# A change to a kernel

A Trainium2 kernel in raw Bass. Each change is traced through the code before it is run; then its result is given, and at the end why.

## The inputs

From the reference program:

~~~python
kernel_name = 'mk_decoder_preln_d2_seqx_r8_7d9336'
~~~

The reference program's inputs, by name, type and shape:

~~~text
x: float32 [4, 256, 256]
itok_BxS_13_99985: int32 [4, 256]
ctx_2048: float32 [4, 256, 256]
L0_attn_w_qkv: float32 [256, 768]
L0_attn_w_out: float32 [256, 256]
L0_attn_decay_param: float32 [16]
L0_ffn_W_up: float32 [1024, 256]
L0_ffn_b_up: float32 [1024]
L0_ffn_W_down: float32 [128, 1024]
L0_ffn_b_down: float32 [128]
L0_ffn_W_q: float32 [1024, 128]
L0_ffn_keys: float32 [8, 45, 2, 64]
L0_ffn_down_embed: float32 [2048, 128]
L0_ffn_up_embed: float32 [2048, 256]
L1_attn_conv_w: float32 [3, 256, 192]
L1_attn_conv_b: float32 [192]
L1_attn_wq: float32 [64, 8, 64]
L1_attn_bq: float32 [8, 64]
L1_attn_wk: float32 [64, 8, 64]
L1_attn_bk: float32 [8, 64]
L1_attn_wv: float32 [64, 8, 64]
L1_attn_bv: float32 [8, 64]
L1_attn_wo: float32 [8, 64, 64]
L1_attn_bo: float32 [64]
L1_attn_proj_w: float32 [64, 256]
L1_attn_proj_b: float32 [256]
L1_xattn_Wq: float32 [256, 256]
L1_xattn_bq: float32 [256]
L1_xattn_Wkv: float32 [256, 512]
L1_xattn_bkv: float32 [512]
L1_xattn_Wp: float32 [256, 256]
L1_xattn_bp: float32 [256]
L1_ffn_gate_w: float32 [16, 256]
L1_ffn_bias: float32 [16]
L1_ffn_shared_w1: float32 [176, 256]
L1_ffn_shared_w3: float32 [176, 256]
L1_ffn_shared_w2: float32 [256, 176]
L1_ffn_w1: float32 [16, 176, 256]
L1_ffn_w3: float32 [16, 176, 256]
L1_ffn_w2: float32 [16, 256, 176]
~~~

## The kernel

This version passes the check below. Parts that the changes do not touch are left out, as marked.

~~~python
from contextlib import ExitStack
import numpy as np
import concourse.bass as bass
from concourse import mybir
F32 = mybir.dt.float32
BF16 = mybir.dt.bfloat16
I32 = mybir.dt.int32
I16 = mybir.dt.int16
U32 = mybir.dt.uint32
ALU = mybir.AluOpType
ACT = mybir.ActivationFunctionType
AX = mybir.AxisListType
P = 128
B, T, D = 4, 256, 256
N = B * T
NT = N // P
DC = D // P
HALF = 512
# ... lines 19 to 25 left out
        self.engine, self.semaphore, self.count = engine, semaphore, 0
    def on(self, engine):
        self.engine = engine
# ... lines 29 to 34 left out
    def sb(name, shape, dt=F32):
        return ctx.enter_context(nc.sbuf_tensor(prefix + name, shape, dt))
    def ps(name, shape, dt=F32):
        return ctx.enter_context(nc.psum_tensor(prefix + name, shape, dt))
    def sem(name):
        return ctx.enter_context(nc.semaphore(prefix + name))
# ... lines 41 to 75 left out
def norm_vector(nc, eng, ln, x, chain):
    eng.wait_ge(ln.rstd_ready, ln.norms + 1)
    for t in range(NT):
        nc.vector.tensor_scalar(ln.xn[:, t, :], x[:, t, :], ln.mv[:, t, 0:1], ln.rstd[:, t:t + 1],
                                ALU.subtract, ALU.mult).then_inc(ln.normed, 1)
# ... lines 81 to 91 left out
def norm_scalar(nc, act, ln, place):
    for t in range(NT):
        act.wait_ge(ln.turned_ready, ln.tiles + t + 1)
        nc.scalar.copy(place(t), ln.turned[:, t % 2, 0:D].rearrange("p (c n) -> p c n", c=DC)).then_inc(ln.copied, 1)
def start_stage(nc, x, ident, x_dram):
    with ExitStack() as ctx:
        sb, ps, sem = scope(nc, ctx, "st_")
# ... lines 99 to 115 left out
def linear_attention(nc, sh, i):
    x, xT, ident = sh.x, sh.xT, sh.ident
    with ExitStack() as ctx:
        sb, ps, sem = scope(nc, ctx, "a0_")
# ... lines 120 to 151 left out
        def _(pool):
# ... lines 153 to 169 left out
            for c in range(DC):
                pool.wait_ge(scanned, c + 1)
                nc.gpsimd.tensor_tensor(kv[:, c, :], q[:, c, :], run_kv[:, c, :], ALU.mult).then_inc(qkv_ready, 1)
            norm_pool(nc, pool, ln, ln.norms + 1)
        @block.tensor
        def _(pe):
# ... lines 176 to 197 left out
            for t in range(NT):
                h, n = divmod(t, HALF // P)
# ... lines 200 to 235 left out
        def _(dve):
# ... lines 237 to 250 left out
            for c in range(DC):
                last = nc.vector.tensor_scalar(gain[:, c, :], gain[:, c, :], decay[:, c:c + 1], None, ALU.mult)
            chain.step(last)
            n = 0
            for i, (c, kind, h) in enumerate(groups):
                at = slice(h * HALF, (h + 1) * HALF)
                if kind == VALUE:
                    dve.wait_ge(projected, i + 1)
                    dve.wait_ge(phi_done, n)
                    nc.vector.tensor_tensor(kv[:, c, at], proj[:, i % 4, :], k[:, c, at], ALU.mult).then_inc(kv_done, 1)
# ... lines 261 to 265 left out
                if kind == QUERY and h == NH - 1:
                    dve.wait_ge(kv_done, NH * (c + 1))
                    dve.wait_ge(phi_done, n)
                    nc.vector.tensor_tensor_scan(run_k[:, c, :], gain[:, c, :], k[:, c, :], 0.0, ALU.mult, ALU.add)
                    chain.step(nc.vector.tensor_tensor_scan(run_kv[:, c, :], gain[:, c, :], kv[:, c, :], 0.0,
                                                            ALU.mult, ALU.add))
                    dve.sem_inc(scanned, 1)
                    nc.vector.tensor_tensor(k[:, c, :], q[:, c, :], run_k[:, c, :], ALU.mult).then_inc(qk_ready, 1)
# ... lines 274 to 278 left out
            for h in range(NH):
                for c in range(DC):
                    at = slice(h * HALF, (h + 1) * HALF)
                    dve.wait_ge(spread_ready, h * DC + c + 1)
                    nc.vector.tensor_tensor(q[:, c, at], proj[:, h * DC + c, :], kv[:, c, at], ALU.mult).then_inc(heads_ready, 1)
# ... lines 284 to 288 left out
EXPERTS_T = 4
PER_EXPERT = 12500 // EXPERTS_T
def load_tokens(sp, sh, i):
    sp.dma_start(sh.ids[:, :], i["ids"].broadcast_to([P, N])).then_inc(sh.tokens_loaded, 16)
    sp.dma_start(sh.ctxT[:, :, :], i["ctxT"]).then_inc(sh.tokens_loaded, 16)
def token_experts(nc, sh, i):
    x, xT, ident, ctxT = sh.x, sh.xT, sh.ident, sh.ctxT
    with ExitStack() as ctx:
        sb, ps, sem = scope(nc, ctx, "m0_")
# ... lines 298 to 300 left out
        own = sb("own", [P, EXPERTS_T, DC, N])
# ... lines 302 to 314 left out
        def _(pool):
            for e in range(EXPERTS_T):
                pool.wait_ge(masks_ready, e + 1)
                pool.wait_ge(ln.copied, ln.tiles + NT)
                for c in range(DC):
                    last = nc.gpsimd.tensor_tensor(own[:, e, c, :], xT[:, c, :], mask[:, e, :], ALU.mult)
# ... lines 321 to 323 left out
        def _(pe):
            norm_tensor(nc, pe, ln, ident)
            pe.wait_ge(loaded, 32)
            for i, (e, f, h) in enumerate(groups):
# ... lines 328 to 330 left out
                for d in range(DC):
                    last = nc.tensor.matmul(up[:, i % 4, :], ctxT[:, d, e * D + f * P:e * D + (f + 1) * P],
                                            own[:, e, d, h * HALF:(h + 1) * HALF], start=(d == 0), stop=(d == DC - 1))
# ... lines 334 to 351 left out
        def _(dve):
# ... lines 353 to 356 left out
            for e in range(EXPERTS_T):
# ... lines 358 to 361 left out
                else:
                    chain.step(nc.vector.tensor_scalar(mask[:, e, :], idf[:, :], float(e * PER_EXPERT), None, ALU.is_ge))
                    nc.vector.scalar_tensor_tensor(mask[:, e, :], idf[:, :], float((e + 1) * PER_EXPERT), mask[:, e, :],
                                                   ALU.is_lt, ALU.mult).then_inc(masks_ready, 1)
            for i, (e, f, h) in enumerate(groups):
                at = slice(h * HALF, (h + 1) * HALF)
                dve.wait_ge(silu_ready, i + 1)
                nc.vector.tensor_tensor(hid[:, e, f, at], up[:, i % 4, :], hid[:, e, f, at], ALU.mult).then_inc(hid_ready, 1)
# ... lines 370 to 387 left out
    sb, ps, sem = scope(nc, ctx, "r0_")
# ... lines 389 to 395 left out
    sb, ps, sem = scope(nc, ctx, "p0_")
# ... lines 397 to 411 left out
        sb, ps, sem = scope(nc, ctx, "r1_")
# ... lines 413 to 480 left out
def weigh_experts(nc, sh, r):
    x, ident = sh.x, sh.ident
    with ExitStack() as ctx:
        sb, ps, sem = scope(nc, ctx, "r2_")
# ... lines 485 to 507 left out
        def _(pool):
            for u in range(UNITS):
                t, h = divmod(u, HEADS_R)
# ... lines 511 to 516 left out
                nc.gpsimd.tensor_tensor(sums[u % SUMS].rearrange("p (a b) -> p a b", b=KEYS),
                                        a.broadcast_to([P, KEYS, KEYS]), b.broadcast_to([P, KEYS, KEYS]),
# ... lines 519 to 521 left out
        def _(pe):
# ... lines 523 to 548 left out
            for u in range(UNITS):
                t, h = divmod(u, HEADS_R)
# ... lines 551 to 564 left out
        def _(act):
# ... lines 566 to 574 left out
            def exps(g):
                for u in range(BATCH * g, BATCH * (g + 1)):
                    t, h = divmod(u, HEADS_R)
# ... lines 578 to 608 left out
        def _(dve):
            chain = sh.chain.on(dve)
            def choose(t):
# ... lines 612 to 617 left out
                a = best[:, 0, :, :].rearrange("p h (a o) -> p h a o", o=1).broadcast_to([P, HEADS_R, TOP, TOP])
                b = best[:, 1, :, :].rearrange("p h (o b) -> p h o b", o=1).broadcast_to([P, HEADS_R, TOP, TOP])
# ... lines 620 to 625 left out
                nc.vector.tensor_scalar(neg_max[:, t % 2, :], kept[:, t % 2, :, 0], -1.0, None, ALU.mult)
                top = kept[:, t % 2, :, 0:1].broadcast_to([P, HEADS_R, TOP])
# ... lines 628 to 633 left out
            def mask(u):
                t, h = divmod(u, HEADS_R)
                dve.wait_ge(exp_done, u + 1)
                nc.vector.scalar_tensor_tensor(w[:, u % RING, :], sums[u % SUMS], kept[:, t % 2, h, TOP - 1:TOP],
                                               w[:, u % RING, :], ALU.is_ge, ALU.mult).then_inc(masked, 1)
            def weigh(u):
                t, h = divmod(u, HEADS_R)
# ... lines 641 to 644 left out
                nc.vector.scalar_tensor_tensor(w[:, u % RING, :], w[:, u % RING, :], scale[:, t % 2, h:h + 1],
                                               z[:, :, :].rearrange("p a b -> p (a b)")[:, 0:PAIRS],
                                               ALU.mult, ALU.mult).then_inc(weighted, 1)
# ... lines 648 to 653 left out
            for u in range(UNITS):
                t, h = divmod(u, HEADS_R)
# ... lines 656 to 666 left out
HEADS_B = 8
# ... lines 668 to 674 left out
        sb, ps, sem = scope(nc, ctx, "b0_")
# ... lines 676 to 686 left out
def convolve(nc, sh, s, i):
    x, ident = sh.x, sh.ident
    with ExitStack() as ctx:
        sb, ps, sem = scope(nc, ctx, "b1_")
# ... lines 691 to 727 left out
        def _(pe):
# ... lines 729 to 732 left out
            for part, m in ((0, 2 * WIDTH), (1, WIDTH)):
                for h in range(NH):
                    for n in range(TAPS * DC):
                        j, d = divmod(n, DC)
# ... lines 737 to 742 left out
            for h in range(NH):
                pe.wait_ge(conv_taken, h + 1)
                for c in range(CB):
                    for which in range(2):
                        if n >= 2:
                            pe.wait_ge(heads_taken, n - 1)
                        at = slice(which * WIDTH, (which + 1) * WIDTH)
# ... lines 750 to 764 left out
        def _(dve):
# ... lines 766 to 777 left out
            for h in range(NH):
                for c in range(CB):
                    for dst, bias, scale in ((s.qh, b_q, HD_B ** -0.5), (s.kh, b_k, 1.0)):
                        dve.wait_ge(heads_ready, n + 1)
                        nc.vector.tensor_scalar(dst[:, c, h * HALF:(h + 1) * HALF], acc[:, 4 + n % 2, :], bias[:, c:c + 1],
                                                scale, ALU.add, ALU.mult).then_inc(heads_taken, 1)
                        n += 1
def attend_in_blocks(nc, sh, s):
    x, ident = sh.x, sh.ident
    with ExitStack() as ctx:
        sb, ps, sem = scope(nc, ctx, "b2_")
        p = sb("p", [P, 2, HEADS_B, P])
        pT = sb("pT", [P, 2, HEADS_B, P])
        row_max, row_sum = sb("row_max", [P, 2, HEADS_B]), sb("row_sum", [P, 2, HEADS_B])
        heads_out, joined = sb("heads_out", [P, 2, WIDE_B]), sb("joined", [WIDTH + 1, 2, P])
        scores = ps("scores", [P, 2, 2, HALF])
        turned = ps("turned", [P, 2, HALF])
        mixed = ps("mixed", [P, 1, HALF])
        out = ps("out", [P, 1, HALF])
        ones_ready = sem("ones_ready")
        scored, masked, shifted, exp_done, sum_ready, probs_ready = (
            sem("scored"), sem("masked"), sem("shifted"), sem("exp_done"), sem("sum_ready"), sem("probs_ready"))
# ... lines 800 to 805 left out
        def _(pool):
            nc.gpsimd.memset(joined[WIDTH:WIDTH + 1, :, :], 1.0).then_inc(ones_ready, 1)
            pool.wait_ge(ones_ready, 1)
            for t in range(NT):
                pool.wait_ge(sum_ready, t + 1)
                nc.gpsimd.tensor_tensor(p[:, t % 2, :, :], p[:, t % 2, :, :],
                                        row_sum[:, t % 2, :].rearrange("p (h o) -> p h o", o=1).broadcast_to([P, HEADS_B, P]),
                                        ALU.mult).then_inc(probs_ready, 1)
            norm_pool(nc, pool, sh.ln, sh.ln.norms + 1)
        @block.tensor
        def _(pe):
            def score(t):
                if t >= 2:
                    pe.wait_ge(masked, t - 1)
                for h in range(HEADS_B):
                    c, j = divmod(h, 2)
                    at = slice(j * HD_B, (j + 1) * HD_B)
                    last = nc.tensor.matmul(scores[:, t % 2, j, c * P:(c + 1) * P], s.qh[at, c, t * P:(t + 1) * P],
                                            s.kh[at, c, t * P:(t + 1) * P], start=True, stop=True)
                last.then_inc(scored, 1)
# ... lines 826 to 834 left out
            def mix(t):
# ... lines 836 to 838 left out
                for h in range(HEADS_B):
                    c, j = divmod(h, 2)
                    last = nc.tensor.matmul(mixed[j * HD_B:(j + 1) * HD_B, 0, c * P:(c + 1) * P],
                                            s.vh[:, t, h * HD_B:(h + 1) * HD_B], pT[:, t % 2, j * CB + c, :],
# ... lines 843 to 869 left out
        def _(act):
# ... lines 871 to 875 left out
            for t in range(NT):
                act.wait_ge(turned_ready, t + 1)
                nc.scalar.copy(pT[:, t % 2, :, :].rearrange("p h n -> p (h n)"),
                               turned[:, :, :].rearrange("p a b -> p (a b)")).then_inc(turned_copied, 1)
                act.wait_ge(mixed_ready, t + 1)
                nc.scalar.copy(heads_out[:, t % 2, :], mixed[:, 0, :]).then_inc(mixed_copied, 1)
# ... lines 882 to 884 left out
        def _(dve):
            chain = sh.chain.on(dve)
            def prepare(t):
                dve.wait_ge(scored, t + 1)
                if t >= 2:
                    dve.wait_ge(turned_ready, t - 1)
                nc.vector.tensor_tensor(p[:, t % 2, :, :], scores[:, t % 2, :, :].rearrange("p j (c n) -> p (j c) n", n=P),
                                        s.mask[:, :].rearrange("p (o n) -> p o n", o=1).broadcast_to([P, HEADS_B, P]),
# ... lines 893 to 895 left out
                nc.vector.tensor_tensor(p[:, t % 2, :, :], p[:, t % 2, :, :],
                                        row_max[:, t % 2, :].rearrange("p (h o) -> p h o", o=1).broadcast_to([P, HEADS_B, P]),
                                        ALU.subtract).then_inc(shifted, 1)
            def sums(t):
                dve.wait_ge(exp_done, t + 1)
                chain.step(nc.vector.tensor_reduce(row_sum[:, t % 2, :], p[:, t % 2, :, :], AX.X, ALU.add))
                nc.vector.reciprocal(row_sum[:, t % 2, :], row_sum[:, t % 2, :]).then_inc(sum_ready, 1)
# ... lines 903 to 922 left out
HEADS_C = 16
HD_C = D // HEADS_C
PARTS = 4
# ... lines 926 to 928 left out
WC = HEADS_C * PARTS * HD_C // P
def context_weights(nc, ctx, sh):
    sb, ps, sem = scope(nc, ctx, "cw_")
# ... lines 932 to 937 left out
def cross_attention(nc, sh, i):
    with ExitStack() as ctx:
        sb, ps, sem = scope(nc, ctx, "c0_")
        s = Buffers()
        s.qT = sb("qT", [P, WC, N], BF16)
        s.kT = sb("kT", [P, WC, N], BF16)
        s.v = sb("v", [P, NT, D], BF16)
        s.q_scale = sb("q_scale", [P, NT, HEADS_C])
# ... lines 946 to 952 left out
def quantise(nc, sh, s, i):
    x, xT, ident, ctxT = sh.x, sh.xT, sh.ident, sh.ctxT
    with ExitStack() as ctx:
        sb, ps, sem = scope(nc, ctx, "c1_")
# ... lines 957 to 962 left out
        scale, inverse = sb("scale", [P, NT, HEADS_C]), sb("inverse", [P, NT, HEADS_C])
        q_inverse = sb("q_inverse", [P, NT, HEADS_C])
        v_inverse = sb("v_inverse", [P, DC])
        parts = sb("parts", [P, NT, HEADS_C, PARTS, HD_C], BF16)
# ... lines 967 to 988 left out
        def _(pe):
            pe.wait_ge(sh.context_loaded, CONTEXT_LOADS)
            pe.wait_ge(zeroed, 3)
            for n in range(2 * NT):
# ... lines 993 to 1003 left out
                if n < NT and n % 2 == 1:
                    g = n // 2
                    c, h = divmod(g, NH)
# ... lines 1007 to 1013 left out
            for split, src in ((k_split, parts), (v_rounded, vTb), (q_split, parts)):
                for t in range(NT) if src is not vTb else range(2):
# ... lines 1016 to 1018 left out
                    for c in range(WC):
                        if src is vTb:
                            m, d = divmod(4 * DC * t + c, DC)
# ... lines 1022 to 1028 left out
        def _(act):
            act.wait_ge(sh.context_loaded, CONTEXT_LOADS)
            rows_done = 0
            def take_row(n):
                act.wait_ge(rows_ready, n + 1)
                if n < NT:
                    nc.scalar.copy(k[:, n, :], rowb[:, n % 2, 0:D]).then_inc(rows_taken, 1)
                else:
                    nc.scalar.activation(q[:, n - NT, :], rowb[:, n % 2, 0:D], ACT.Copy, scale=HD_C ** -0.5).then_inc(rows_taken, 1)
            for n in range(NT):
                take_row(n)
                if n % 2 == 1:
                    g = n // 2
                    c, h = divmod(g, NH)
                    act.wait_ge(cols_ready, g + 1)
                    nc.scalar.activation(vT[:, c, h * HALF:(h + 1) * HALF], colb[:, g % 2, :], ACT.Identity,
                                         bias=b_v[:, c:c + 1]).then_inc(cols_taken, 1)
            norm_scalar(nc, act, ln, lambda t: xT[:, :, t * P:(t + 1) * P])
            for n in range(NT, 2 * NT):
                take_row(n)
            n = 0
            for dst in (s.kT, s.v, s.qT):
                for t in range(NT) if dst is not s.v else range(2):
                    act.wait_ge(turned_ready, n + 1)
                    src = turnedb[:, n % 2, :]
                    if dst is s.v:
                        nc.scalar.copy(s.v[:, 4 * t:4 * t + 4, :].rearrange("p m n -> p (m n)"), src).then_inc(turned_copied, 1)
                    else:
                        nc.scalar.copy(dst[:, :, t * P:(t + 1) * P], src.rearrange("p (c n) -> p c n", n=P)).then_inc(turned_copied, 1)
                    n += 1
        @block.vector
        def _(dve):
            chain = sh.chain.on(dve)
            norm_vector(nc, dve, ln, x, chain)
            def heads(a, at):
                return a[:, at, :].rearrange("p t (h d) -> p (t h) d", d=HD_C)
            def spread(a, at):
                return a[:, at, :].rearrange("p t (h o) -> p (t h) o", o=1).broadcast_to([P, HT * HEADS_C, HD_C])
            def scales(a, at, scale_out, inverse_out):
                chain.step(nc.vector.tensor_reduce(scale_out[:, at, :].rearrange("p t h -> p (t h)"), heads(a, at), AX.X, ALU.max,
                                                   apply_absolute_value=True))
                chain.step(nc.vector.tensor_scalar(scale_out[:, at, :], scale_out[:, at, :], 1.0 / LEVELS, SCALE_LEAST,
                                                   ALU.mult, ALU.max))
                chain.step(nc.vector.reciprocal(inverse_out[:, at, :], scale_out[:, at, :]))
            def integers(a, at, inverse_out):
                chain.step(nc.vector.tensor_tensor(heads(a, at), heads(a, at), spread(inverse_out, at), ALU.mult))
                chain.step(nc.vector.tensor_scalar(a[:, at, :], a[:, at, :], ROUND, ROUND, ALU.add, ALU.subtract))
                chain.step(nc.vector.tensor_scalar(a[:, at, :], a[:, at, :], LEVELS, -LEVELS, ALU.min, ALU.max))
            def part(at, r):
                return parts[:, at, :, r, :].rearrange("p t h d -> p (t h) d")
            dve.wait_ge(zeroed, 1)
            for half in range(NT // HT):
                at = slice(half * HT, (half + 1) * HT)
                dve.wait_ge(rows_taken, (half + 1) * HT)
                scales(k, at, scale, inverse)
                integers(k, at, inverse)
                chain.step(nc.vector.tensor_tensor(heads(k, at), heads(k, at), spread(scale, at), ALU.mult))
                chain.step(nc.vector.tensor_copy(part(at, 0), heads(k, at)))
                chain.step(nc.vector.tensor_tensor(heads(k, at), heads(k, at), part(at, 0), ALU.subtract))
                chain.step(nc.vector.tensor_copy(part(at, 1), heads(k, at)))
                nc.vector.tensor_tensor(part(at, 2), heads(k, at), part(at, 1), ALU.subtract).then_inc(k_split, 1)
            dve.wait_ge(cols_taken, DC * NH)
            chain.step(nc.vector.tensor_reduce(s.v_scale[:, :], vT[:, :, :], AX.X, ALU.max, apply_absolute_value=True))
            chain.step(nc.vector.tensor_scalar(s.v_scale[:, :], s.v_scale[:, :], 1.0 / LEVELS, SCALE_LEAST, ALU.mult, ALU.max))
            chain.step(nc.vector.reciprocal(v_inverse[:, :], s.v_scale[:, :]))
            for c in range(DC):
                last = nc.vector.tensor_scalar(vT[:, c, :], vT[:, c, :], v_inverse[:, c:c + 1], ROUND, ALU.mult, ALU.add)
            chain.step(last)
            chain.step(nc.vector.tensor_scalar(vT[:, :, :], vT[:, :, :], ROUND, None, ALU.subtract))
            nc.vector.tensor_scalar(vTb[:, :, :], vT[:, :, :], LEVELS, -LEVELS, ALU.min, ALU.max).then_inc(v_rounded, 1)
            for half in range(NT // HT):
                at = slice(half * HT, (half + 1) * HT)
                dve.wait_ge(rows_taken, NT + (half + 1) * HT)
                scales(q, at, s.q_scale, q_inverse)
                integers(q, at, q_inverse)
                dve.wait_ge(turned_ready, NT)
                for r in range(PARTS - 1):
                    last = nc.vector.tensor_copy(part(at, r), heads(q, at))
                last.then_inc(q_split, 1)
def attend(nc, sh, s):
    x, ident = sh.x, sh.ident
    with ExitStack() as ctx:
        sb, ps, sem = scope(nc, ctx, "c2_")
# ... lines 1112 to 1120 stand in the diff
        probs = sb("probs", [P, RING, N], I16)
        rounded = sb("rounded", [P, ROUNDED, N], BF16)
# ... lines 1123 to 1128 stand in the diff
        tail = ps("tail", [P, 1, HALF])
        scored, bias_ready, exp_done, rounded_ready = sem("scored"), sem("bias_ready"), sem("exp_done"), sem("rounded_ready")
        turned = [sem("turned%d" % n) for n in range(TURNED)]
        mixed_ready, o_ready, oT_ready, oT_copied, out_ready, out_added = (
            sem("mixed_ready"), sem("o_ready"), sem("oT_ready"), sem("oT_copied"), sem("out_ready"), sem("out_added"))
        def mixes_at(h):
            if h < HELD:
                return ()
            if h < 2 * HELD:
                return 2 * (h - HELD), 2 * (h - HELD) + 1
            return (h,)
        def turned_count(u):
            return 16 * (u // TURNED + 1)
        block = ctx.enter_context(nc.Block())
        @block.sync
        def _(sp):
            for u in range(UNITS_C):
                sp.wait_ge(rounded_ready, u + 1)
                if u >= TURNED:
                    sp.wait_ge(mixed_ready, u - TURNED + 1)
# ... lines 1149 to 1155 stand in the diff
                nc.gpsimd.tensor_copy(rounded[:, u % ROUNDED, :], probs[:, u % RING, :]).then_inc(rounded_ready, 1)
            norm_pool(nc, pool, sh.ln, sh.ln.norms + 1)
        @block.tensor
        def _(pe):
            def score(u):
# ... lines 1161 to 1170 stand in the diff
                pe.wait_ge(turned[u % TURNED], turned_count(u))
# ... lines 1172 to 1179 stand in the diff
                if t >= 1:
                    pe.wait_ge(out_added, t)
                for c in range(DC):
                    last = nc.tensor.transpose(tail[:, 0, c * P:(c + 1) * P], o[:, c * P:(c + 1) * P], ident[:, :])
                last.then_inc(oT_ready, 1)
            def finish_b(t):
                pe.wait_ge(oT_copied, t + 1)
                for c in range(DC):
                    nc.tensor.matmul(tail[:, 0, 0:D], oT[:, c, :], s.w_p[:, c, :], start=(c == 0), stop=False)
                nc.tensor.matmul(tail[:, 0, 0:D], s.ones[:, :], s.b_p[:, :], start=False, stop=True).then_inc(out_ready, 1)
            for u in range(UNITS_C + MIX_LAG):
                if u < UNITS_C:
                    score(u)
                if u >= MIX_LAG:
                    t, h = divmod(u - MIX_LAG, HEADS_C)
                    for m in mixes_at(h):
                        mix(t * HEADS_C + m)
                    if h == TURN_AT and t >= 1:
                        finish_a(t - 1)
                    if h == PROJECT_AT and t >= 1:
                        finish_b(t - 1)
            finish_a(NT - 1)
            finish_b(NT - 1)
        @block.scalar
        def _(act):
            for u in range(UNITS_C):
                t, h = divmod(u, HEADS_C)
                act.wait_ge(bias_ready, u + 1)
                if u >= RING:
                    act.wait_ge(rounded_ready, u - RING + 1)
                nc.scalar.activation(probs[:, u % RING, :], scores[:, u % SCORED, :, :].rearrange("p a b -> p (a b)"), ACT.Exp,
                                     bias=bias[:, t, h:h + 1], scale=s.q_scale[:, t, h:h + 1],
                                     accum_out=row_sum[:, t, h:h + 1]).then_inc(exp_done, 1)
        @block.vector
        def _(dve):
            chain = sh.chain.on(dve)
            def row_max(u):
                t, h = divmod(u, HEADS_C)
                dve.wait_ge(scored, u + 1)
                chain.step(nc.vector.tensor_reduce(neg_max[:, t, h:h + 1], scores[:, u % SCORED, :, :].rearrange("p a b -> p (a b)"),
                                                   AX.X, ALU.max, negate=True))
                nc.vector.tensor_scalar(bias[:, t, h:h + 1], neg_max[:, t, h:h + 1], s.q_scale[:, t, h:h + 1], LOG_LEVELS,
                                        ALU.mult, ALU.add).then_inc(bias_ready, 1)
            def normalise(t):
                dve.wait_ge(exp_done, HEADS_C * (t + 1))
                chain.step(nc.vector.reciprocal(row_sum[:, t, :], row_sum[:, t, :]))
# ... lines 1226 to 1235 stand in the diff
                    dve.wait_ge(out_ready, t)
                for c in range(DC):
                    last = nc.vector.tensor_scalar(oT[:, c, :], tail[:, 0, c * P:(c + 1) * P], s.v_scale[:, c:c + 1], None, ALU.mult)
                last.then_inc(oT_copied, 1)
            def residual(t):
                dve.wait_ge(out_ready, t + 1)
                nc.vector.tensor_tensor(x[:, t, :], x[:, t, :], tail[:, 0, 0:D], ALU.add).then_inc(out_added, 1)
                dve.wait_ge(out_added, t + 1)
                norm_statistics(nc, dve, sh, t)
            for u in range(UNITS_C):
                row_max(u)
                if u >= MIX_LAG + HEADS_C:
                    t, h = divmod(u - MIX_LAG, HEADS_C)
                    if h == 0:
                        normalise(t - 1)
                    if h == SCALE_AT:
                        scale_values(t - 1)
                    if h == ADD_AT:
                        residual(t - 1)
            residual(NT - 2)
            normalise(NT - 1)
            scale_values(NT - 1)
            residual(NT - 1)
EXPERTS = 16
KEPT = 2
INNER = 176
RANKS = EXPERTS + 1
PICKS = KEPT * NT
SORTED = KEPT * NT + EXPERTS
GROUP = 4
OUT_STORES = 4
FAR = INNER - P
EW_LOADS = 16 * (DC + 2)
def expert_weights(nc, ctx, sh):
    sb, ps, sem = scope(nc, ctx, "ew_")
    ew = sh.ew = Buffers()
    ew.w13 = sb("w13", [P, DC, RANKS * 2 * INNER])
    ew.w2 = sb("w2", [P, 2, RANKS, D])
    ew.rows_in = nc.dram_tensor("sorted_rows", (SORTED * P, D), F32).ap()
    ew.rows_out = nc.dram_tensor("expert_rows", (SORTED * P, D), F32).ap()
    ew.loaded, ew.zeroed = sem("loaded"), sem("zeroed")
    ew.padded = sem("padded")
def load_experts(sp, ew, i):
    for c in range(DC):
        sp.dma_start(ew.w13[:, c, :], i["w13"][c]).then_inc(ew.loaded, 16)
    sp.dma_start(ew.w2[:, 0, :, :], i["w2_near"]).then_inc(ew.loaded, 16)
    sp.wait_ge(ew.padded, 1)
    sp.dma_start(ew.w2[0:FAR, 1, :, :], i["w2_far"]).then_inc(ew.loaded, 16)
    zeros = ew.w2[P // 2:, 1, 0:1, :].broadcast_to([P // 2, 2 * SORTED, D])
    sp.dma_start(ew.rows_in.rearrange("(j p) d -> p j d", p=P // 2), zeros).then_inc(ew.zeroed, 16)
def routed_experts(nc, sh, i, out_dram, out_stored):
    with ExitStack() as ctx:
        sb, ps, sem = scope(nc, ctx, "e0_")
        s = Buffers()
        s.xn = sb("xn", [P, NT, D])
        s.place = sb("place", [P, PICKS], U32)
        s.weight = sb("weight", [P, KEPT, NT])
        s.tile_expert = sb("tile_expert", [P, SORTED], I32)
        s.gated = sb("gated", [P, 2, 2 * P])
        s.ready = sem("ready")
        route(nc, sh, s, i)
        mix_experts(nc, sh, s, out_dram, out_stored)
def route(nc, sh, s, i):
    x, xT, ident = sh.x, sh.xT, sh.ident
    with ExitStack() as ctx:
        sb, ps, sem = scope(nc, ctx, "e1_")
        ln = norm_buffers(sb, ps, sh)
        ln.xn = s.xn
        gate, bias = sb("gate", [P, DC, EXPERTS]), sb("bias", [P, EXPERTS])
        number, number_i = sb("number", [P, SORTED]), sb("number_i", [P, SORTED], I32)
        score, chosen = sb("score", [P, NT, EXPERTS]), sb("chosen", [P, NT, EXPERTS])
        best, at, atf = sb("best", [P, NT, 8]), sb("at", [P, NT, 8], U32), sb("atf", [P, NT, 8])
        picked = sb("picked", [P, PICKS, EXPERTS])
        pickedb = sb("pickedb", [P, PICKS, EXPERTS], BF16)
        ranked = sb("ranked", [P, PICKS, EXPERTS])
        total, placef = sb("total", [P, NT]), sb("placef", [P, PICKS])
        earlier, onesb = sb("earlier", [P, P], BF16), sb("onesb", [P, P], BF16)
        tiles, end, start = sb("tiles", [P, EXPERTS]), sb("end", [P, EXPERTS]), sb("start", [P, EXPERTS])
        before, ones = sb("before", [P, SORTED, EXPERTS]), sb("ones", [P, EXPERTS])
        expert = sb("expert", [P, SORTED])
# ... lines 1316 to 1323 left out
        def _(sp):
            sp.dma_start(gate[:, :, :], i["gate"]).then_inc(loaded, 16)
            sp.dma_start(bias[:, :], i["bias"].broadcast_to([P, EXPERTS])).then_inc(loaded, 16)
# ... lines 1327 to 1338 left out
        def _(pe):
# ... lines 1340 to 1351 left out
            for j in range(PICKS):
                last = nc.tensor.matmul(ranks[:, j + 1:, :], onesb[:, :],
                                        pickedb[:, j:j + 1, :].broadcast_to([P, PICKS - j, EXPERTS]),
# ... lines 1355 to 1363 left out
        def _(dve):
# ... lines 1365 to 1370 left out
            chain.step(nc.vector.tensor_tensor(chosen[:, :, :], score[:, :, :],
                                               bias[:, :].rearrange("p (o e) -> p o e", o=1).broadcast_to([P, NT, EXPERTS]), ALU.add))
# ... lines 1373 to 1380 left out
            for k in range(KEPT):
                last = nc.vector.tensor_tensor(picked[:, k * NT:(k + 1) * NT, :], atf[:, :, k:k + 1].broadcast_to([P, NT, EXPERTS]),
                                               numbers.broadcast_to([P, NT, EXPERTS]), ALU.is_equal)
            chain.step(last)
            nc.vector.tensor_copy(pickedb[:, :, :], picked[:, :, :]).then_inc(picked_ready, 1)
            for k in range(KEPT):
                last = nc.vector.tensor_tensor(ranked[:, k * NT:(k + 1) * NT, :], picked[:, k * NT:(k + 1) * NT, :],
                                               score[:, :, :], ALU.mult)
# ... lines 1389 to 1392 left out
            for k in range(KEPT):
                nc.vector.tensor_tensor(s.weight[:, k, :], s.weight[:, k, :], total[:, :], ALU.mult)
            dve.wait_ge(rank_ready, 1)
            chain.step(nc.vector.tensor_scalar(tiles[:, :], ranks[:, PICKS, :], 1.0 / P, (P - 1.0) / P - 0.5 + 0.25 / P,
                                               ALU.mult, ALU.add))
            chain.step(nc.vector.tensor_scalar(tiles[:, :], tiles[:, :], ROUND, ROUND, ALU.add, ALU.subtract))
            chain.step(nc.vector.tensor_tensor_scan(end[:, :], ones[:, :], tiles[:, :], 0.0, ALU.mult, ALU.add))
            nc.vector.tensor_tensor(before[:, :, :], end[:, :].rearrange("p (o e) -> p o e", o=1).broadcast_to([P, SORTED, EXPERTS]),
                                    number[:, :].rearrange("p (j o) -> p j o", o=1).broadcast_to([P, SORTED, EXPERTS]), ALU.is_le)
            chain.step(nc.vector.tensor_tensor(start[:, :], end[:, :], tiles[:, :], ALU.subtract))
            chain.step(nc.vector.scalar_tensor_tensor(ranked[:, :, :], start[:, :].rearrange("p (o e) -> p o e", o=1).broadcast_to([P, PICKS, EXPERTS]),
                                                      float(P), ranks[:, 0:PICKS, :], ALU.mult, ALU.add))
            chain.step(nc.vector.tensor_tensor(ranked[:, :, :], ranked[:, :, :], picked[:, :, :], ALU.mult))
            chain.step(nc.vector.tensor_reduce(placef[:, :], ranked[:, :, :], AX.X, ALU.add))
            nc.vector.tensor_copy(s.place[:, :], placef[:, :]).then_inc(s.ready, 1)
            chain.step(nc.vector.tensor_reduce(expert[:, :], before[:, :, :], AX.X, ALU.add))
            nc.vector.tensor_scalar(s.tile_expert[:, :], expert[:, :], EXPERTS - 1.0, None, ALU.min).then_inc(s.ready, 1)
def mix_experts(nc, sh, s, out_dram, out_stored):
    x, xT, ident, ew = sh.x, sh.xT, sh.ident, sh.ew
    with ExitStack() as ctx:
        sb, ps, sem = scope(nc, ctx, "e2_")
# ... lines 1414 to 1431 left out
        def _(pool):
            pool.wait_ge(s.ready, 1)
            pool.wait_ge(ew.zeroed, 16)
            for j in range(PICKS):
                nc.gpsimd.indirect_dma_start(ew.rows_in, bass.IndirectOffsetOnAxis(s.place[:, j:j + 1], 0),
                                             s.xn[:, j % NT, :], None).then_inc(scattered, 16)
            pool.wait_ge(stored, 16 * (SORTED // GROUP))
            for t in range(NT):
                for k in range(KEPT):
                    j = k * NT + t
                    nc.gpsimd.indirect_dma_start(row[:, j, :], None, ew.rows_out,
                                                 bass.IndirectOffsetOnAxis(s.place[:, j:j + 1], 0)).then_inc(fetched[t // 2], 16)
        @block.sync
        def _(sp):
# ... lines 1446 to 1455 left out
            for n in range(OUT_STORES):
                at = slice(n * NT // OUT_STORES, (n + 1) * NT // OUT_STORES)
# ... lines 1458 to 1531 left out
        def _(dve):
            def gate(u):
                dve.wait_ge(silu_ready, u + 1)
                nc.vector.tensor_tensor(s.gated[:, u % 2, 0:INNER], hidden[:, u % 2, INNER:2 * INNER],
                                        s.gated[:, u % 2, 0:INNER], ALU.mult).then_inc(gated_ready, 1)
# ... lines 1537 to 1556 left out
            for t in range(NT):
                for k in range(KEPT):
# ... lines 1559 to 1561 left out
                    nc.vector.scalar_tensor_tensor(x[:, t, :], row[:, k * NT + t, :], s.weight[:, k, t:t + 1], x[:, t, :],
                                                   ALU.mult, ALU.add).then_inc(added, 1)
def decoder(nc, i, out):
    with ExitStack() as ctx:
        sb, ps, sem = scope(nc, ctx, "")
# ... lines 1567 to 1652 left out
~~~

## The check

Each version is built for the chip and then run in the instruction-level simulator with its race detector on. The run must end, and the outputs must be finite and agree with the reference within bounds. A version can fail by a data race, a semaphore race, a deadlock, NaN or inf, wrong values, a read of memory that it has not written, or a refusal by the build. The simulator fills memory that was never written with NaN and refuses most reads of bytes that still belong to an earlier tile.

## Change 1, to the kernel above

~~~diff
--- before.py
+++ after.py
@@ -1112,9 +1112,11 @@
         SCORED = 3
         RING = 4
         ROUNDED = 6
-        TURNED = 13
+        TURNED = 12
         MIX_LAG = 8
         HELD = 2
+        PAIR_C = 2 * HD_C
+        PLACE_AT = 4
         TURN_AT, SCALE_AT, PROJECT_AT, ADD_AT = 4, 6, 9, 11
         LOG_LEVELS = float(np.log(LEVELS_P))
         UNITS_C = NT * HEADS_C
@@ -1123,6 +1125,8 @@
         pT = sb("pT", [P, TURNED, NT, P], BF16)
         neg_max, bias = sb("neg_max", [P, NT, HEADS_C]), sb("bias", [P, NT, HEADS_C])
         row_sum = sb("row_sum", [P, NT, HEADS_C])
+        placed = sb("placed", [P, 2, WC, 2, P], BF16)
+        q_placed, placed_zeroed = sem("q_placed"), sem("placed_zeroed")
         o, oT = sb("o", [P, D]), sb("oT", [P, DC, P])
         scores = ps("scores", [P, SCORED, 2, HALF])
         mixed = ps("mixed", [P, 1, HALF])
@@ -1149,7 +1153,26 @@
                 sp.dma_start_transpose(pT[:, u % TURNED, :, :], rounded[:, u % ROUNDED, :]).then_inc(turned[u % TURNED], 16)
         @block.gpsimd
         def _(pool):
+            def place(t):
+                if t >= 2:
+                    pool.wait_ge(scored, HEADS_C * (t - 1))
+                for own in range(2):
+                    at = slice(own * P // 2, (own + 1) * P // 2)
+                    nc.gpsimd.tensor_copy(placed[at, t % 2, :, own, :], s.qT[at, :, t * P:(t + 1) * P]).then_inc(q_placed, 1)
+            for half in range(2):
+                for own in range(2):
+                    at = slice(own * P // 2, (own + 1) * P // 2)
+                    nc.gpsimd.memset(placed[at, half, :, 1 - own, :], 0.0).then_inc(placed_zeroed, 1)
+                if half == 0:
+                    place(0)
+            pool.wait_ge(q_placed, 2)
+            pool.wait_ge(placed_zeroed, 4)
             for u in range(UNITS_C):
+                t, h = divmod(u, HEADS_C)
+                if h == PLACE_AT and t + 1 < NT:
+                    pool.wait_ge(rounded_ready, u)
+                    place(t + 1)
+                    pool.wait_ge(q_placed, 2 * (t + 2))
                 pool.wait_ge(exp_done, u + 1)
                 if u >= ROUNDED:
                     pool.wait_ge(turned[(u - ROUNDED) % TURNED], turned_count(u - ROUNDED))
@@ -1161,10 +1184,12 @@
                 t, h = divmod(u, HEADS_C)
                 if u >= SCORED:
                     pe.wait_ge(exp_done, u - SCORED + 1)
-                at = slice(h % 2 * P // 2, (h % 2 + 1) * P // 2)
+                if h == 0:
+                    pe.wait_ge(q_placed, 2 * (t + 1))
+                    pe.wait_ge(placed_zeroed, 2 * min(t + 1, 2))
                 for n in range(2):
-                    last = nc.tensor.matmul(scores[:, u % SCORED, n, :], s.qT[at, h // 2, t * P:(t + 1) * P],
-                                            s.kT[at, h // 2, n * HALF:(n + 1) * HALF], start=True, stop=True)
+                    last = nc.tensor.matmul(scores[:, u % SCORED, n, :], placed[:, t % 2, h // 2, h % 2, :],
+                                            s.kT[:, h // 2, n * HALF:(n + 1) * HALF], start=True, stop=True)
                 last.then_inc(scored, 1)
             def mix(u):
                 t, h = divmod(u, HEADS_C)
@@ -1172,8 +1197,8 @@
                 if h == 0 and t >= 1:
                     pe.wait_ge(o_ready, t)
                 for n in range(NT):
-                    last = nc.tensor.matmul(mixed[:, 0, h * HD_C:(h + 1) * HD_C], pT[:, u % TURNED, n, :],
-                                            s.v[:, n, h * HD_C:(h + 1) * HD_C], start=(n == 0), stop=(n == NT - 1))
+                    last = nc.tensor.matmul(mixed[:, 0, h * PAIR_C:(h + 1) * PAIR_C], pT[:, u % TURNED, n, :],
+                                            s.v[:, n, h // 2 * PAIR_C:(h // 2 + 1) * PAIR_C], start=(n == 0), stop=(n == NT - 1))
                 last.then_inc(mixed_ready, 1)
             def finish_a(t):
                 pe.wait_ge(o_ready, t + 1)
@@ -1226,10 +1251,13 @@
                 dve.wait_ge(mixed_ready, HEADS_C * (t + 1))
                 if t >= 1:
                     dve.wait_ge(oT_ready, t)
-                nc.vector.tensor_tensor(o[:, :].rearrange("p (h d) -> p h d", d=HD_C),
-                                        mixed[:, 0, 0:D].rearrange("p (h d) -> p h d", d=HD_C),
-                                        row_sum[:, t, :].rearrange("p (h o) -> p h o", o=1).broadcast_to([P, HEADS_C, HD_C]),
-                                        ALU.mult).then_inc(o_ready, 1)
+                for own in range(2):
+                    last = nc.vector.tensor_tensor(
+                        o[:, :].rearrange("p (c two d) -> p c two d", two=2, d=HD_C)[:, :, own, :],
+                        mixed[:, 0, :].rearrange("p (c four d) -> p c four d", four=4, d=HD_C)[:, :, 3 * own, :],
+                        row_sum[:, t, :].rearrange("p (c two o) -> p c two o", two=2, o=1)[:, :, own, :].broadcast_to([P, HEADS_C // 2, HD_C]),
+                        ALU.mult)
+                last.then_inc(o_ready, 1)
             def scale_values(t):
                 dve.wait_ge(oT_ready, t + 1)
                 if t >= 1:
~~~

### Trace

1. The diff, hunk by hunk.
- Constants: `TURNED` goes from 13 to 12; `PAIR_C` = 32 and `PLACE_AT` = 4 are new.
- Buffers: `placed` [128, 2, WC, 2, 128] bf16; semaphores `q_placed` and `placed_zeroed`.
- Pool: `place(t)`, four memsets, two opening waits, and an extra placement inside the unit loop.
- PE `score`: two waits at `h == 0`; lhsT comes from `placed` and rhs from all 128 partitions of `s.kT`.
- PE `mix`: 32 output columns at `h * PAIR_C`, with a pair's columns of `s.v`.
- DVE `normalise`: two `tensor_tensor` over strided views of `o`, `mixed` and `row_sum`, with `o_ready` on the second.

2. Shapes and space. HD_C = 16 and WC = 16·4·16/128 = 8. `placed` takes 2·8·2·128·2 = 8192 bytes per partition. `pT` loses one slot of 8·128·2 = 2048 bytes, so growth is 6144. Does it fit? The printed attend buffers come to pT 24576, placed 8192, rounded 12288, probs 8192, three statistics 1536 and o/oT 2048, or 56832. Printed cross-attention buffers add qT 16384, kT 16384, v 4096 and q_scale 512. That makes 94208. `ew.w13` (47872) with `ew.w2` (34816) adds 82688, giving 176896 against the roughly 212992 usable in the Trainium skill's page "SBUF — State Buffer". The earlier version stands at 170752 with them. With them about 35 KiB is left for x, xT, context and weights. The full total is in left-out lines.

3. Who writes each byte of `placed`? `place` with own = 0 writes partitions 0-63 of slot 0; own = 1 writes partitions 64-127 of slot 1. The memset writes `placed[at, half, :, 1 - own, :]`: partitions 0-63 of slot 1, partitions 64-127 of slot 0. Both halves of both slots are covered for each of the two buffers, without overlap. A later `place` never touches the zeroes.

4. Does the product stay the same? For h = 5, lhsT is `placed[:, t % 2, 2, 1, :]`: zero in 0-63 and qT in 64-127. The old slice was at = 64..127 of column block 2. For h = 4 it is 0-63. The other half multiplies kT by zero. Could kT hold NaN there? Those rows are the neighbour head's, and quantise copies `dst[:, :, t * P:(t + 1) * P]` on all partitions for every t, while the old code read both halves across even and odd heads. They are finite. K = 128, N = 512 fits one bank.

5. First read on PE. Pool's order is memset ×2 (placed_zeroed 2), place(0) (q_placed 2), memset ×2 (placed_zeroed 4). At u = 0 PE waits for 2 and 2; at u = 16 for q_placed 4 and placed_zeroed 4; at u = 112 for 16 and 4. Pool issues place(1) at u = 4, ending at 4, and place(7) at u = 100, ending at 16. Every count is reached exactly.

6. Can increments be confused? Pool waits q_placed 2 and placed_zeroed 4 before the loop, and q_placed 2(t+2) after each placement. So place(t+1) adds only once the former count stood. Could a half-1 memset satisfy placed_zeroed 2 ahead of a half-0 one? Each Q7 core takes instructions in queue order, and an instruction's completion joins all eight cores with idle ones answering too, per the Trainium skill's page "GPSIMD Engine Reference". Completion of a later one therefore does not overtake an earlier one.

7. Reuse of `placed`. place(2) runs at u = 20, after scored ≥ 16, that is after every score of tile 0. place(7) waits scored ≥ 96, covering tiles 0 to 5. `scored` is on the last matmul of each unit, and matmuls complete in program order. The overwrite of Pool's own place(0) follows the q_placed wait. No access is left unordered.

8. Source of the Pool copies. `s.qT` was written by Scalar in quantise, whose scope and block end before attend's block. `s.qT` is only read here. Both operands are SBUF bf16 with dim 0 as partitions and dims [8, 128], starting at 0 or 64; the copy is value preserving.

9. Could the new waits close a cycle? score(16) needs place(1) at Pool u = 4. That needs rounded_ready 4, hence exp_done 4, hence scores 0-3 only. In the middle, score(64) needs Pool at u = 52. Units below 52 need `turned` of at most 45, whose DMA needs mixed_ready 34. PE, after iteration 63, has mixed through unit 55. The last, score(112), needs Pool at u = 100; units below it need turned 93, so mixed_ready 82, well under 104. DVE's normalise is not in this path.

10. `TURNED` = 12. DMA u waits mixed_ready u − 11. Held units: mix(16t) runs at PE iteration 16t + 10 and needs DMA 16t, which needs mixed_ready 16t − 11, long past. score(16t+10) needs exp_done 16t + 8; exp(16t+7) needs rounded_ready 16t + 4; Pool's round 16t + 3 needs turned 16t − 3, then mixed_ready 16t − 14. This is met too. Do two transposes share one semaphore in flight? DMA u + 12 waits mixed_ready u + 1, and mix(u) had waited for `turned_count(u)`, so no. `pT` slots follow the same order, and 128 units need no divisibility by 12.

11. `mix`: h = 15 writes 480..511, the end of the one bank. v columns for h = 15 are 224..255, inside 256. Each group ends before the next begins; `start` clears bits, not data, so earlier heads' sums stay, as the Trainium skill's page "PSUM — Partial Sum Buffer" states.

12. `normalise`: head 2c's own columns are 64c + 0..15, index four = 0. Head 2c+1 starts at 64c + 32 and its own values are the second 16, 64c + 48..63, index 3. `3 * own` gives 0 and 3. `row_sum` index (c, own) is head 2c + own, and `o` matches. All operands are [128, 8, 16]; only one tensor comes from PSUM. The preceding reciprocal is closed by `chain.step`.

13. One increment for two DVE ops: VectorE is a strict FIFO, so `o_ready` on the second covers the first, which writes disjoint columns. PE's mix of the next tile waits `o_ready` ≥ t at h = 0, after both PSUM reads. DVE waits mixed_ready 16(t+1) before them, so the bank is never shared. The old `oT_ready` wait still stands before both writes to `o`.

14. Weighing: the riskiest new access is PE's read of `placed[:, t % 2, h // 2, h % 2, :]` against Pool's rewrite two tiles later. It is closed by `pool.wait_ge(scored, HEADS_C * (t - 1))` on one side and `pe.wait_ge(q_placed, 2 * (t + 1))` on the other. The remaining doubts are the unprinted space total and the detector's view of paired Pool increments. The forecast is a pass.

Verdict before the run: it passes the check (chance of passing: 86 in 100).

### Result

The version passed the check. It also gave the right result on a Trainium2 chip.

## Why change 1 passed

A near version failed with a data race:

~~~text
RaceCondition: Serialization hazard (Pool instruction with Q7 core 0 writing SBUF partitions 64-79 then Pool instruction with Q7 core 4 writing SBUF partitions 64-79): the earlier instruction is Pool instruction #119 and engine Pool is only synchronized with Pool instructions through #117 when the current instruction issues; two Q7 cores both reading, or both writing, the same 16 SBUF partitions at the same time can corrupt data and hang the Pool engine (seen on trn2 hardware). Make the Pool engine wait for the earlier instruction's completion before it issues the current one.
Earlier instruction:
[cut]
~~~

From that version to this one:

~~~diff
--- before.py
+++ after.py
@@ -1166,8 +1166,12 @@
                 if half == 0:
                     place(0)
+            pool.wait_ge(q_placed, 2)
+            pool.wait_ge(placed_zeroed, 4)
             for u in range(UNITS_C):
                 t, h = divmod(u, HEADS_C)
                 if h == PLACE_AT and t + 1 < NT:
+                    pool.wait_ge(rounded_ready, u)
                     place(t + 1)
+                    pool.wait_ge(q_placed, 2 * (t + 2))
                 pool.wait_ge(exp_done, u + 1)
                 if u >= ROUNDED:
~~~

It could most easily have broken among Pool's own instructions. `place` and the memsets use 64-partition operands. With cores counted from the start partition (a settled fact that the message shows), the `own = 1` half puts core 0 on partitions 64-79. The copy into `rounded[:, u % ROUNDED, :]` starts at 0 and puts core 4 there. The bytes differ, but the message forbids two cores writing the same 16 partitions at once. The Trainium skill's GPSIMD page adds that consecutive Pool instructions are no barrier between cores.

The near version lacks the added waits. Its #119 is likely the last half-1 memset, unfinished when the first `rounded` copy issues: `exp_done` reaches back through PE's `q_placed` wait only to `place(0)`, which fits "through #117". `pool.wait_ge(placed_zeroed, 4)` closes that pair. In the loop, `pool.wait_ge(rounded_ready, u)` finishes earlier wide copies before `place(t + 1)`, and `pool.wait_ge(q_placed, 2 * (t + 2))` finishes the placement before the next wide copy. That the loop pairs would fail alone is not run.

The trace in hindsight. The forecast was right, but no step met the Pool core overlap. Steps 5 to 7 closed counts and reuse of `placed`; step 6 read the added waits only as count bookkeeping, and step 8 noted starts "at 0 or 64" without their effect on cores. Step 14 named PE's read against Pool's rewrite as riskiest.

Step 9 is false in "DVE's normalise is not in this path": mixed_ready 34 needs mix(32), which waits `o_ready` 2 from normalise(1). No cycle follows, since that call comes after row_max(40), and PE issues score(40) and mix(31) first.

Step 2's space total rested on left-out lines; the build settles it. The pass also settles step 14's doubt about paired increments for the detector.

To carry over. When a change adds Pool instructions starting at partition 64 beside Pool instructions starting at 0, map each core from each operand's start, and check for a completion wait in both directions wherever different cores touch the same 16 partitions, even in different buffers.
